# Per-field gather schedule for the embedding prefetch, with new step tables for the GpSimd shuffles and linear products

A Trainium2 kernel in raw Bass, reviewed for correctness before it was run.

## The reference

~~~python
import numpy as np
import jax
import jax.numpy as jnp
def _softmax(x, axis=-1):
    return jax.nn.softmax(x, axis=axis)
def _gelu(x):
    return jax.nn.gelu(x, approximate=True)
def _silu(x):
    return jax.nn.silu(x)
def _sigmoid(x):
    return jax.nn.sigmoid(x)
def _layernorm(x, axis=-1, eps=1e-05):
    m = jnp.mean(x, axis=axis, keepdims=True)
    v = jnp.var(x, axis=axis, keepdims=True)
    return (x - m) / jnp.sqrt(v + eps)
def _scatter_add(tgt, idx, src, axis=0):
    return tgt.at[idx].add(src)
def _segment_sum(src, seg, n):
    return jax.ops.segment_sum(src, seg, n)
kernel_name = 'mk_rec_standalone_d1_rec_r8_1d18ba'
def setup_inputs(seed: int=0):
    np.random.seed(seed)
    _w = jnp.asarray
    def _rec_inputs():
        import jax
        import jax.numpy as jnp
        _rk = jax.random.key(seed)
        r_X = jax.random.randint(jax.random.fold_in(_rk, 1), (2048, 39), 0, 1000, jnp.int32)
        return r_X
    r_X = _rec_inputs()
    def _L0_rec_setup():
        import jax, jax.numpy as jnp
        import numpy as np
        NUM_FIELDS = 39
        VOCAB_PER_FIELD = 1000
        EMB = 64
        HEADS = 2
        LAYERS = 3
        BATCH = 2048
        FLAT = NUM_FIELDS * EMB
        def _mhsa(x, Wq, Wk, Wv, Wr):
            B, n, D = x.shape
            dh = D // HEADS
            q = (x @ Wq).reshape(B, n, HEADS, dh)
            k = (x @ Wk).reshape(B, n, HEADS, dh)
            v = (x @ Wv).reshape(B, n, HEADS, dh)
            scores = jnp.einsum('bihd,bjhd->bhij', q, k)
            attn = jax.nn.softmax(scores, axis=-1)
            out = jnp.einsum('bhij,bjhd->bihd', attn, v).reshape(B, n, D)
            out = out + x @ Wr
            return jax.nn.relu(out)
        key = jax.random.key(seed)
        ks = jax.random.split(key, 12)
        X = jax.random.randint(ks[0], (BATCH, NUM_FIELDS), 0, VOCAB_PER_FIELD, dtype=jnp.int64 if jax.config.jax_enable_x64 else jnp.int32)
        emb_table = jax.random.normal(ks[1], (NUM_FIELDS * VOCAB_PER_FIELD, EMB), jnp.float32) * 0.05
        WQ = jax.random.normal(ks[2], (LAYERS, EMB, EMB), jnp.float32) * 0.05
        WK = jax.random.normal(ks[3], (LAYERS, EMB, EMB), jnp.float32) * 0.05
        WV = jax.random.normal(ks[4], (LAYERS, EMB, EMB), jnp.float32) * 0.05
        WR = jax.random.normal(ks[5], (LAYERS, EMB, EMB), jnp.float32) * 0.05
        W1 = jax.random.normal(ks[6], (FLAT, 512), jnp.float32) * 0.02
        b1 = jnp.zeros((512,), jnp.float32)
        W2 = jax.random.normal(ks[7], (512, 256), jnp.float32) * 0.02
        b2 = jnp.zeros((256,), jnp.float32)
        W3 = jax.random.normal(ks[8], (256, 1), jnp.float32) * 0.02
        b3 = jnp.zeros((1,), jnp.float32)
        Wlin = jax.random.normal(ks[9], (FLAT, 1), jnp.float32) * 0.02
        return {'X': X, 'emb_table': emb_table, 'WQ': WQ, 'WK': WK, 'WV': WV, 'WR': WR, 'W1': W1, 'b1': b1, 'W2': W2, 'b2': b2, 'W3': W3, 'b3': b3, 'Wlin': Wlin}
    _L0_rec_all = _L0_rec_setup()
    _L0_rec_in = {k: v for k, v in _L0_rec_all.items() if k in ('emb_table', 'WQ', 'WK', 'WV', 'WR', 'W1', 'b1', 'W2', 'b2', 'W3', 'b3', 'Wlin')}
    del _L0_rec_all
    return {'r_X': r_X, 'L0_rec_emb_table': _L0_rec_in['emb_table'], 'L0_rec_WQ': _L0_rec_in['WQ'], 'L0_rec_WK': _L0_rec_in['WK'], 'L0_rec_WV': _L0_rec_in['WV'], 'L0_rec_WR': _L0_rec_in['WR'], 'L0_rec_W1': _L0_rec_in['W1'], 'L0_rec_b1': _L0_rec_in['b1'], 'L0_rec_W2': _L0_rec_in['W2'], 'L0_rec_b2': _L0_rec_in['b2'], 'L0_rec_W3': _L0_rec_in['W3'], 'L0_rec_b3': _L0_rec_in['b3'], 'L0_rec_Wlin': _L0_rec_in['Wlin']}
def reference(r_X, L0_rec_emb_table, L0_rec_WQ, L0_rec_WK, L0_rec_WV, L0_rec_WR, L0_rec_W1, L0_rec_b1, L0_rec_W2, L0_rec_b2, L0_rec_W3, L0_rec_b3, L0_rec_Wlin):
    import jax
    import jax.numpy as jnp
    def _L0_rec_ref(X, emb_table, WQ, WK, WV, WR, W1, b1, W2, b2, W3, b3, Wlin):
        import jax, jax.numpy as jnp
        import numpy as np
        NUM_FIELDS = 39
        VOCAB_PER_FIELD = 1000
        EMB = 64
        HEADS = 2
        LAYERS = 3
        BATCH = 2048
        FLAT = NUM_FIELDS * EMB
        def _mhsa(x, Wq, Wk, Wv, Wr):
            B, n, D = x.shape
            dh = D // HEADS
            q = (x @ Wq).reshape(B, n, HEADS, dh)
            k = (x @ Wk).reshape(B, n, HEADS, dh)
            v = (x @ Wv).reshape(B, n, HEADS, dh)
            scores = jnp.einsum('bihd,bjhd->bhij', q, k)
            attn = jax.nn.softmax(scores, axis=-1)
            out = jnp.einsum('bhij,bjhd->bihd', attn, v).reshape(B, n, D)
            out = out + x @ Wr
            return jax.nn.relu(out)
        offsets = jnp.arange(NUM_FIELDS, dtype=X.dtype) * VOCAB_PER_FIELD
        embed_x = emb_table[X + offsets[None, :]]
        att = embed_x
        for i in range(LAYERS):
            att = _mhsa(att, WQ[i], WK[i], WV[i], WR[i])
        B = att.shape[0]
        att_output = jax.nn.relu(att.reshape(B, FLAT) @ Wlin)
        h = embed_x.reshape(B, FLAT)
        h = jax.nn.relu(h @ W1 + b1)
        h = jax.nn.relu(h @ W2 + b2)
        dnn_output = jax.nn.relu(h @ W3 + b3)
        return jax.nn.sigmoid(att_output + dnn_output)
    y = _L0_rec_ref(r_X, L0_rec_emb_table, L0_rec_WQ, L0_rec_WK, L0_rec_WV, L0_rec_WR, L0_rec_W1, L0_rec_b1, L0_rec_W2, L0_rec_b2, L0_rec_W3, L0_rec_b3, L0_rec_Wlin)
    return y
_drawn_inputs = setup_inputs
def setup_inputs(seed=0):
    import zlib
    import numpy as np
    out = dict(_drawn_inputs(seed))
    spreads = {'L0_rec_b1': (0.0, 0.8), 'L0_rec_b2': (0.0, 0.8)}
    factors = {'L0_rec_emb_table': 8.0,
     'L0_rec_WQ': 8.0,
     'L0_rec_WK': 8.0,
     'L0_rec_WV': 8.0,
     'L0_rec_WR': 8.0,
     'L0_rec_W1': 8.0,
     'L0_rec_W2': 8.0,
     'L0_rec_W3': 8.0,
     'L0_rec_Wlin': 8.0}
    for name, (base, spread) in spreads.items():
        noise = np.random.default_rng([zlib.crc32(name.encode()), seed]).standard_normal(out[name].shape)
        drawn = base * np.exp(spread * noise) if base else spread * noise
        out[name] = jnp.asarray(drawn.astype(out[name].dtype))
    for name, factor in factors.items():
        out[name] = (out[name] * factor).astype(out[name].dtype)
    return out
~~~

## The kernel before

This version passed the check below.

~~~python
from contextlib import ExitStack
import concourse.bass as bass
from concourse import mybir
F32 = mybir.dt.float32
F32R = mybir.dt.float32r
I32 = mybir.dt.int32
ALU = mybir.AluOpType
ACTF = mybir.ActivationFunctionType
AX = mybir.AxisListType
def autoint(nc, X, table, WQ, WK, WV, WR, W1, b1, W2, b2, W3, b3, Wlin, out):
    BATCH, F = X.shape
    VOCAB = table.shape[0] // F
    D = table.shape[1]
    L = WQ.shape[0]
    H = 2
    DH = D // H
    N1, N2 = W1.shape[1], W2.shape[1]
    TB = 128
    TILES = BATCH // TB
    NP = TB // 2
    UP = 8
    C = UP * F
    UL = NP // UP
    NU = L * UL
    TOTAL = TILES * NU
    XC = NP * F
    FC = (F + 1) // 2
    LASTW = (F - 2 * (FC - 1)) * D
    BK = 4
    NB = FC // BK
    ER = 10
    HF = H * F
    FOLDS = (F - 1).bit_length()
    KR = 64 + F
    W = 512
    KC = N1 // 128
    EAT = W - TB
    G = UP
    SR = 256
    YR = HF + D
    VS = 3
    PS = 2
    XS = 5
    EXP_AT, PV_AT, NEW_AT = 1, 2, 3
    LEAD = 2
    STEPS = TOTAL + NEW_AT + 1
    L1_STEPS = FC - 1
    H1T_AT = L1_STEPS
    L2_AT = H1T_AT + 1
    GAP = 2
    def chunk_step(t, n):
        return (t - 1) * NU + n - 3 if t > 1 else n + 1
    def chunk_at(s):
        t, n = ((s + 3) // NU + 1, (s + 3) % NU) if s > FC else (1, s - 1)
        return (t, n) if 0 < t < TILES and 0 <= n < FC else None
    def shuffle_step(t, k):
        return max(chunk_step(t, BK * k + BK - 1) + 1, (t - 1) * NU + UL + 1 + k)
    ctx = ExitStack()
    with ctx:
        def sb(name, shape, dt=F32):
            return ctx.enter_context(nc.sbuf_tensor(name, shape, dt))
        def bank(name):
            return ctx.enter_context(nc.psum_tensor(name, [128, W], F32))
        def sem(name):
            return ctx.enter_context(nc.semaphore(name))
        ident = sb("ident", [128, 128])
        ones_c = sb("ones_c", [128, 1])
        w_hi = sb("w_hi", [128, L, 3 * 128], F32R)
        w_lo = sb("w_lo", [128, L, 3 * 128], F32R)
        w1 = sb("w1", [128, FC, N1])
        w2 = sb("w2", [128, KC, N2])
        b1_b = sb("b1_b", [128, N1])
        b2_b = sb("b2_b", [128, N2])
        w3_b = sb("w3_b", [128, N2])
        b3_b = sb("b3_b", [128, 1])
        wl_in = sb("wl_in", [F, 2, D])
        wl = sb("wl", [128, F])
        idx_in = sb("idx_in", [128, TILES, F], I32)
        f_off = sb("f_off", [128, F], I32)
        idx_t = sb("idx_t", [128, 2, F], I32)
        emb = sb("emb", [128, ER, 2 * D])
        embT = sb("embT", [128, 2, FC, TB])
        xs = sb("xs", [128, L + 1, XC])
        x_hi = sb("x_hi", [128, XS, C], F32R)
        x_lo = sb("x_lo", [128, XS, C], F32R)
        w_all = embT[:, 1].rearrange("q c b -> q (c b)")[:, 0:L * (3 * 128 + D)].rearrange("q (l c) -> q l c", l=L)
        yv = sb("yv", [128, L, UP, YR])
        v_sb = sb("v_sb", [KR, VS, H, G, DH])
        v_x = sb("v_x", [KR, VS, G, DH])
        mx = sb("mx", [KR, G, H])
        sd = sb("sd", [KR, G, H, F])
        pe_sb = sb("pe_sb", [KR, G, H, F])
        den = sb("den", [KR, G, H])
        rd = sb("rd", [KR, G, H])
        pn = sb("pn", [KR, PS, G, H, 64])
        pt = sb("pt", [KR, G, 2, F])
        red = sb("red", [128, TILES * NP])
        w_in = red[0:D, 0:2 * L * D].rearrange("q (k d) -> q k d", d=D)
        wT = red[0:D, 2 * L * D:4 * L * D].rearrange("q (k d) -> q k d", d=D)
        h1 = sb("h1", [128, N1])
        h1T = sb("h1T", [128, KC, 128])
        h2 = sb("h2", [128, N2])
        h2w = sb("h2w", [128, N2])
        dnn = sb("dnn", [128, TILES])
        att_o = sb("att_o", [128, TILES])
        dnn_o = sb("dnn_o", [128, TILES])
        tot = sb("tot", [128, TILES])
        y_out = sb("y_out", [TILES, 128])
        X0, X1, Ob, Mb = (bank(n) for n in ("X0", "X1", "Ob", "Mb"))
        XB = [X0, X1]
        SV = ctx.enter_context(nc.psum_tensor("SV", [128, 4 * W], F32))
        sv_regions = SV[0:KR, :].rearrange("q (g w) -> q g w", w=SR)
        sv_scores = sv_regions[:, :, 0:HF].rearrange("q g (h f) -> q g h f", f=F)
        sv_values = sv_regions[:, :, HF:HF + D].rearrange("q g (h c) -> q h g c", c=DH)
        ld_w = sem("ld_w")
        ld_i = sem("ld_i")
        ld_d = sem("ld_d")
        pre_pool = sem("pre_pool")
        pre_dve = sem("pre_dve")
        pre_pe = sem("pre_pe")
        weights_ready = sem("weights_ready")
        idx_ready = sem("idx_ready")
        idx_copied = sem("idx_copied")
        gathered = [sem(f"gathered{k}") for k in range(ER)]
        first_tr_ps = sem("first_tr_ps")
        first_embT = sem("first_embT")
        tr_ps = sem("tr_ps")
        embT_ready = sem("embT_ready")
        shuffled = sem("shuffled")
        l1_ps = sem("l1_ps")
        h1_ready = sem("h1_ready")
        h1T_ps = sem("h1T_ps")
        h1T_ready = sem("h1T_ready")
        l2_ps = sem("l2_ps")
        h2_ready = sem("h2_ready")
        h2w_ready = sem("h2w_ready")
        lin_step = sem("lin_step")
        red_done = sem("red_done")
        red_last = sem("red_last")
        dchain = sem("dchain")
        xh_ready = sem("xh_ready")
        xl_ready = sem("xl_ready")
        y_ps = sem("y_ps")
        y_ready = sem("y_ready")
        sv_ps = sem("sv_ps")
        v_ready = sem("v_ready")
        v_moved = [sem(f"v_moved{k}") for k in range(VS)]
        mx_ready = sem("mx_ready")
        sd_ready = sem("sd_ready")
        e_ready = sem("e_ready")
        den_ready = sem("den_ready")
        rd_ready = sem("rd_ready")
        pn_ready = sem("pn_ready")
        t_ps = sem("t_ps")
        pt_ready = sem("pt_ready")
        o_ps = sem("o_ps")
        x_new = sem("x_new")
        fin_pe = sem("fin_pe")
        fin_dve = sem("fin_dve")
        fin_act = sem("fin_act")
        stored = sem("stored")
        LD_W = 16 * (2 + 2 * L + 2 * L + 2)
        LD_D = 16 * 7
        block = ctx.enter_context(nc.Block())
        def half(tile, j):
            return tile[:, j * (G // 2):(j + 1) * (G // 2)].rearrange("q g h f -> q (g h f)")
        def landed(t, n):
            done = sum(16 * min(2, F - 2 * m) for m in range(n % ER, n + 1, ER))
            return t * sum(16 * min(2, F - 2 * m) for m in range(n % ER, FC, ER)) + done
        def chunk_count(t, n):
            return (t - 1) * FC + n + 1
        def layer_of(u):
            return (u % NU) // UL
        def tile_step(s):
            return s // NU, s % NU
        def layer_cols(u):
            return slice((u % UL) * C, (u % UL + 1) * C)
        def x_pair(u, e, p):
            at = (u % UL) * C + p * F
            return xs[64 * e:64 * e + D, layer_of(u), at:at + F]
        def at_least(eng, semaphore, value):
            if value > 0:
                eng.wait_ge(semaphore, value)
        @block.sync
        def _(sp):
            sp.dma_start(idx_in[:], X.rearrange("(t p) f -> p t f", p=TB)).then_inc(ld_i, 16)
            sp.dma_start(w_in[:, 0:L, :], WQ.rearrange("l d c -> d l c")).then_inc(ld_w, 16)
            sp.dma_start(w_in[:, L:2 * L, :], WK.rearrange("l d c -> d l c")).then_inc(ld_w, 16)
            sp.wait_ge(pre_pool, 1)
            for l in range(L):
                for e in range(2):
                    lo = 64 * e
                    sp.dma_start(w_all[lo:lo + D, l, 256 + lo:256 + lo + D], WR[l]).then_inc(ld_w, 16)
                    sp.dma_start(w_all[lo:lo + D, l, 384:384 + D], WV[l]).then_inc(ld_w, 16)
            for e in range(2):
                sp.dma_start(wl_in[:, e, :], Wlin.rearrange("(f d) o -> f (d o)", f=F)).then_inc(ld_w, 16)
            sp.dma_start(w1[:, 0:FC - 1, :],
                         W1[0:(FC - 1) * 128, :].rearrange("(c p) n -> p c n", p=128)).then_inc(ld_d, 16)
            sp.dma_start(w1[0:LASTW, FC - 1, :], W1[(FC - 1) * 128:, :]).then_inc(ld_d, 16)
            sp.dma_start(w2[:], W2.rearrange("(c p) n -> p c n", p=128)).then_inc(ld_d, 16)
            sp.dma_start(b1_b[:], b1[None, :].to_broadcast([128, N1])).then_inc(ld_d, 16)
            sp.dma_start(b2_b[:], b2[None, :].to_broadcast([128, N2])).then_inc(ld_d, 16)
            sp.dma_start(w3_b[:], W3.rearrange("n o -> o n").to_broadcast([128, N2])).then_inc(ld_d, 16)
            sp.dma_start(b3_b[:], b3[None, :].to_broadcast([128, 1])).then_inc(ld_d, 16)
            for u in range(TOTAL):
                sp.wait_ge(v_ready, u + 1)
                for b in range(2):
                    lo, hi = 64 * b, 64 * (1 - b)
                    sp.dma_start(v_x[hi:hi + F, u % VS, :, :], v_sb[lo:lo + F, u % VS, 1 - b, :, :]).then_inc(v_moved[u % VS], 16)
            sp.wait_ge(fin_act, 1)
            sp.dma_start(out.rearrange("(t p) o -> t (p o)", p=128), y_out[:]).then_inc(stored, 16)
            sp.wait_ge(stored, 16)
        def shuffle(eng, t, k, e, odd):
            n = BK - 1 if odd and k == NB - 1 else BK
            src = embT[64 * odd:64 * odd + D, t % 2, k * BK:k * BK + n, NP * e:NP * (e + 1)]
            dst = xs[64 * e:64 * e + D, 0, :].rearrange("q (p f) -> q f p", f=F)
            f0 = 2 * BK * k + odd
            return eng.tensor_copy(dst[:, f0:f0 + 2 * (n - 1) + 1:2, :], src)
        @block.gpsimd
        def _(pool):
            nc.gpsimd.memset(w_all, 0.0).then_inc(pre_pool, 1)
            nc.gpsimd.iota(f_off[:], pattern=[[VOCAB, F]], base=0, channel_multiplier=0).then_inc(pre_pool, 1)
            nc.gpsimd.memset(ident[:], 0.0).then_inc(pre_pool, 1)
            pool.wait_ge(pre_pool, 3)
            nc.gpsimd.affine_select(out=ident[:], in_=ident[:], compare_op=ALU.not_equal, fill=1.0, base=0,
                                    pattern=[[-1, 128]], channel_multiplier=1).then_inc(pre_pool, 1)
            nc.gpsimd.memset(pn[:], 0.0).then_inc(pre_pool, 1)
            def gather(t, n):
                if n == 0:
                    nc.gpsimd.tensor_copy(idx_t[:, t % 2, :], idx_in[:, t, :]).then_inc(idx_copied, 1)
                    pool.wait_ge(idx_copied, t + 1)
                before = t * FC + n - ER
                if 0 <= before < FC:
                    pool.wait_ge(first_tr_ps, before // BK + 1)
                elif before >= FC:
                    pool.wait_ge(tr_ps, before - FC + 1)
                for f in range(2 * n, min(2 * n + 2, F)):
                    nc.gpsimd.indirect_dma_start(
                        out=emb[:, n % ER, f % 2 * D:(f % 2 + 1) * D], out_offset=None, in_=table,
                        in_offset=bass.IndirectOffsetOnAxis(ap=idx_t[:, t % 2, f:f + 1], axis=0),
                    ).then_inc(gathered[n % ER], 16)
            def shuffle_for(t, k):
                pool.wait_ge(embT_ready, (t - 1) * FC + BK * (k + 1))
                pool.wait_ge(sv_ps, 2 * ((t - 1) * NU + UL))
                pool.wait_ge(xl_ready, (t - 1) * NU + UL)
                for e in range(2):
                    for odd in range(2):
                        pool.wait_ge(shuffled, t * NB * 4 + k * 4 + e * 2 + odd)
                        shuffle(nc.gpsimd, t, k, e, odd).then_inc(shuffled, 1)
                pool.wait_ge(shuffled, t * NB * 4 + k * 4 + 4)
            def lin(t, k):
                n_steps = (t * UL + k) * FOLDS
                pool.wait_ge(x_new, t * NU + (L - 1) * UL + k + 1)
                prod = xs[:, L, k * C:(k + 1) * C].rearrange("p (n f) -> p n f", f=F)
                nc.gpsimd.tensor_tensor(prod, prod, wl[:, None, :].to_broadcast([128, UP, F]),
                                        ALU.mult).then_inc(lin_step, 1)
                n, done = F, 1
                while n > 1:
                    half = (n + 1) // 2
                    pool.wait_ge(lin_step, n_steps + done)
                    at = t * NP + k * UP
                    dst = red[:, at:at + UP] if n == 2 else prod[:, :, 0:n - half]
                    a, b = prod[:, :, 0:n - half], prod[:, :, half:n]
                    if n == 2:
                        a, b = a.rearrange("p n o -> p (n o)"), b.rearrange("p n o -> p (n o)")
                    nc.gpsimd.tensor_tensor(dst, a, b, ALU.add).then_inc(red_done if n == 2 else lin_step, 1)
                    n, done = half, done + 1
                pool.wait_ge(red_done, t * UL + k + 1)
            pool.wait_ge(idx_ready, 1)
            for n in range(FC):
                gather(0, n)
            for s in range(TOTAL):
                t, ts = tile_step(s)
                at_least(pool, sv_ps, 2 * s)
                if s == 0:
                    pool.wait_ge(first_tr_ps, NB)
                for ahead in range(s - 1 + GAP if s > 1 else 0, s + GAP if s else 0):
                    if chunk_at(ahead):
                        pool.wait_ge(gathered[chunk_at(ahead)[1] % ER], landed(*chunk_at(ahead)))
                for k in range(NB):
                    if t + 1 < TILES and s == shuffle_step(t + 1, k):
                        shuffle_for(t + 1, k)
                unit = s - NEW_AT - 1
                if unit >= 0 and layer_of(unit) == L - 1:
                    lin(unit // NU, unit % UL)
                for ahead in range(s + GAP if s else 0, s + GAP + 1):
                    if chunk_at(ahead):
                        gather(*chunk_at(ahead))
            for unit in range(TOTAL - NEW_AT - 1, TOTAL - 1):
                lin(unit // NU, unit % UL)
        @block.tensor
        def _(pe):
            pe.wait_ge(pre_pool, 5)
            pe.wait_ge(ld_w, LD_W)
            for k in range(2 * L):
                nc.tensor.transpose(X0[0:D, k * D:(k + 1) * D], w_in[:, k, :], ident[0:D, 0:D])
            nc.tensor.transpose(X1[0:128, 0:F], wl_in[:].rearrange("f e d -> f (e d)"),
                                ident[0:F, 0:F]).then_inc(pre_pe, 1)
            pe.wait_ge(pre_dve, 1)
            for l in range(L):
                for h in range(H):
                    for e in range(2):
                        last = nc.tensor.matmul([Ob, Mb][h][64 * e:64 * e + D, l * D:(l + 1) * D],
                                                wT[DH * h:DH * (h + 1), L + l, :],
                                                wT[DH * h:DH * (h + 1), l, :], start=True, stop=True)
            last.then_inc(pre_pe, 1)
            pe.wait_ge(weights_ready, 1)
            pe.wait_ge(ld_d, LD_D)
            def first_embedding(k):
                at_least(pe, first_embT, k)
                for c in range(BK):
                    n = k * BK + c
                    w = LASTW if n == FC - 1 else 128
                    pe.wait_ge(gathered[n % ER], landed(0, n))
                    last = nc.tensor.transpose(Mb[0:w, c * 128:(c + 1) * 128], emb[:, n % ER, 0:w], ident[:])
                last.then_inc(first_tr_ps, 1)
            def embedding(t, n):
                w = LASTW if n == FC - 1 else 128
                pe.wait_ge(gathered[n % ER], landed(t, n))
                at_least(pe, embT_ready, chunk_count(t, n) - 1)
                nc.tensor.transpose(Ob[0:w, EAT:EAT + TB], emb[:, n % ER, 0:w], ident[:]).then_inc(tr_ps, 1)
            def dense(t, s):
                if s < L1_STEPS:
                    if s == 0:
                        at_least(pe, h2_ready, t)
                    for n in ([0, 1] if s == 0 else [s + 1]):
                        w = LASTW if n == FC - 1 else 128
                        last = nc.tensor.matmul(Mb[:], embT[0:w, t % 2, n, :], w1[0:w, n, :],
                                                start=(n == 0), stop=(n == FC - 1))
                    if s == L1_STEPS - 1:
                        last.then_inc(l1_ps, 1)
                elif s == H1T_AT:
                    pe.wait_ge(h1_ready, t + 1)
                    for c in range(KC):
                        last = nc.tensor.transpose(Mb[:, c * 128:(c + 1) * 128], h1[:, c * 128:(c + 1) * 128], ident[:])
                    last.then_inc(h1T_ps, 1)
                elif s < L2_AT + 2:
                    pe.wait_ge(h1T_ready, t + 1)
                    for c in range((s - L2_AT) * (KC // 2), (s - L2_AT + 1) * (KC // 2)):
                        last = nc.tensor.matmul(Mb[:, 0:N2], h1T[:, c, :], w2[:, c, :], start=(c == 0), stop=(c == KC - 1))
                    if s == L2_AT + 1:
                        last.then_inc(l2_ps, 1)
            def product(out_ps, l, at, slot):
                nc.tensor.matmul(out_ps, w_hi[:, l, at:at + 128], x_lo[:, slot, :], start=True, stop=False)
                nc.tensor.matmul(out_ps, w_lo[:, l, at:at + 128], x_hi[:, slot, :], start=False, stop=False)
                return nc.tensor.matmul(out_ps, w_hi[:, l, at:at + 128], x_hi[:, slot, :], start=False, stop=True)
            def transposes(u, j):
                for g in range(G // 2):
                    last = nc.tensor.transpose(XB[j][0:KR, g * 128:g * 128 + KR],
                                               pn[:, u % PS, j * (G // 2) + g, :, :].rearrange("q h f -> q (h f)")[:, 0:KR],
                                               ident[0:KR, 0:KR])
                last.then_inc(t_ps, 1)
            def scores(u):
                l = layer_of(u)
                for j in range(2):
                    at_least(pe, sd_ready, 2 * (u - 1) + j + 1)
                    for pp in range(2):
                        for e, b in ((0, 0), (1, 1), (0, 1), (1, 0)):
                            p = 4 * j + 2 * pp + b
                            at = ((2 * j + e) * 2 + pp) * SR
                            last = nc.tensor.matmul(SV[64 * b:64 * b + F, at:at + YR], x_pair(u, e, p),
                                                    yv[64 * e:64 * e + D, l, p, :],
                                                    start=True, stop=True, skip_group_check=True)
                    last.then_inc(sv_ps, 1)
            def attended(u):
                pe.wait_ge(v_moved[u % VS], 32 * (u // VS + 1))
                for p in range(UP):
                    j, pp, b = p // 4, p % 4 // 2, p % 2
                    if p % 4 == 0:
                        pe.wait_ge(pt_ready, 2 * u + j + 1)
                    for e in range(2):
                        g = (2 * j + e) * 2 + pp
                        for h in range(H):
                            lo, po = 64 * h, 64 * e + DH * h
                            v = v_sb[lo:lo + F, u % VS, h, g, :] if b == h else v_x[lo:lo + F, u % VS, g, :]
                            last = nc.tensor.matmul(Ob[po:po + DH, p * F:(p + 1) * F], v, pt[lo:lo + F, g, b, :],
                                                    start=False, stop=True, skip_group_check=True)
                last.then_inc(o_ps, 1)
            for k in range(NB):
                first_embedding(k)
            pe.wait_ge(first_embT, NB)
            for s in range(STEPS):
                t, ts = tile_step(s)
                u = s - PV_AT
                if s < TOTAL:
                    pe.wait_ge(xl_ready, s + 1)
                    for h in range(H):
                        at_least(pe, pt_ready, 2 * (u - 1) + h + 1)
                        product(XB[h][:, 0:C], layer_of(s), h * 128, s % XS).then_inc(y_ps, 1)
                    dense(t, ts)
                at_least(pe, x_new, min(u, TOTAL))
                if chunk_at(s):
                    embedding(*chunk_at(s))
                if 0 <= u < TOTAL:
                    if chunk_at(s - 1):
                        pe.wait_ge(embT_ready, chunk_count(*chunk_at(s - 1)))
                    product(Ob[:, 0:C], layer_of(u), 256, u % XS)
                    pe.wait_ge(pn_ready, u + 1)
                    for j in range(2):
                        pe.wait_ge(y_ready, min(2 * s + j + 1, 2 * TOTAL))
                        transposes(u, j)
                if s < TOTAL:
                    pe.wait_ge(y_ready, 2 * s + 2)
                    scores(s)
                if 0 <= u < TOTAL:
                    attended(u)
            pe.wait_ge(red_done, TILES * UL - 1)
            pe.wait_ge(red_last, 1)
            for t in range(TILES):
                for e in range(2):
                    lo = 64 * e
                    last = nc.tensor.matmul(X0[lo:lo + NP, t:t + 1], red[lo:lo + D, t * NP:(t + 1) * NP],
                                            ones_c[lo:lo + D, :], start=True, stop=True)
            last.then_inc(fin_pe, 1)
            pe.wait_ge(fin_dve, 2)
            nc.tensor.transpose(X1[0:TILES, 0:128], tot[:], ident[:]).then_inc(fin_pe, 1)
        @block.scalar
        def _(act):
            def first_embedding(k):
                act.wait_ge(first_tr_ps, k + 1)
                n = BK - 1 if k == NB - 1 else BK
                last = nc.scalar.copy(embT[:, 0, k * BK:k * BK + n, :].rearrange("q c b -> q (c b)"), Mb[:, 0:n * 128])
                if n < BK:
                    last = nc.scalar.copy(embT[0:LASTW, 0, k * BK + n, :], Mb[0:LASTW, n * 128:])
                last.then_inc(first_embT, 1)
            def evacuate_embedding(t, n):
                w = LASTW if n == FC - 1 else 128
                act.wait_ge(tr_ps, chunk_count(t, n))
                nc.scalar.copy(embT[0:w, t % 2, n, :], Ob[0:w, EAT:EAT + TB]).then_inc(embT_ready, 1)
            def split_high(u):
                if u % NU < UL:
                    act.wait_ge(shuffled, (u // NU + 1) * NB * 4)
                else:
                    act.wait_ge(x_new, u - UL + 1)
                at_least(act, o_ps, u - XS + 1)
                nc.scalar.copy(x_hi[:, u % XS, :], xs[:, layer_of(u), layer_cols(u)]).then_inc(xh_ready, 1)
            act.wait_ge(weights_ready, 1)
            for k in range(NB):
                first_embedding(k)
            for u in range(LEAD):
                split_high(u)
            for s in range(STEPS):
                t, ts = tile_step(s)
                u = s - NEW_AT
                if 0 <= u < TOTAL:
                    act.wait_ge(o_ps, u + 1)
                    if layer_of(u) == L - 1:
                        at_least(act, red_done, (u // NU - 1) * UL + u % UL + 1)
                    nc.scalar.activation(xs[:, layer_of(u) + 1, layer_cols(u)], Ob[:, 0:C], ACTF.Relu).then_inc(x_new, 1)
                if chunk_at(s - 1):
                    evacuate_embedding(*chunk_at(s - 1))
                if s < TOTAL:
                    at_least(act, sv_ps, 2 * s)
                    for h in range(H):
                        act.wait_ge(y_ps, 2 * s + h + 1)
                        nc.scalar.copy(yv[:, layer_of(s), :, h * F:(h + 1) * F],
                                       XB[h][:, 0:C].rearrange("q (p f) -> q p f", f=F)).then_inc(y_ready, 1)
                u = s - EXP_AT
                if 0 <= u < TOTAL:
                    at_least(act, pn_ready, u)
                    for j in range(2):
                        act.wait_ge(sd_ready, 2 * u + j + 1)
                        nc.scalar.activation(half(pe_sb, j), half(sd, j), ACTF.Exp).then_inc(e_ready, 1)
                if s + LEAD < TOTAL:
                    split_high(s + LEAD)
                if s < TOTAL and ts == H1T_AT:
                    act.wait_ge(h1T_ps, t + 1)
                    nc.scalar.activation(h1T[:].rearrange("q k b -> q (k b)"), Mb[:], ACTF.Relu).then_inc(h1T_ready, 1)
                u = s - PV_AT
                if 0 <= u < TOTAL:
                    at_least(act, o_ps, u)
                    for j in range(2):
                        act.wait_ge(t_ps, 2 * u + j + 1)
                        nc.scalar.copy(pt[:, j * (G // 2):(j + 1) * (G // 2), :, :].rearrange("q g b f -> q (g b) f"),
                                       XB[j][0:KR, :].rearrange("q (n f) -> q n f", f=64)[:, :, 0:F]).then_inc(pt_ready, 1)
            act.wait_ge(fin_pe, 2)
            nc.scalar.activation(y_out[:], X1[0:TILES, 0:128], ACTF.Sigmoid).then_inc(fin_act, 1)
        @block.vector
        def _(dve):
            nc.vector.memset(SV[:], 0.0)
            nc.vector.memset(ones_c[:], 1.0)
            dve.wait_ge(ld_i, 16)
            dve.wait_ge(pre_pool, 2)
            nc.vector.tensor_tensor(idx_in[:], idx_in[:],
                                    f_off[:, None, :].to_broadcast([128, TILES, F]), ALU.add).then_inc(idx_ready, 1)
            dve.wait_ge(pre_pe, 1)
            nc.vector.tensor_copy(wl[:], X1[:, 0:F])
            nc.vector.tensor_copy(red[0:D, 2 * L * D:4 * L * D], X0[0:D, 0:2 * L * D]).then_inc(pre_dve, 1)
            for l in range(L):
                nc.vector.tensor_copy(yv[:, l, :, HF:YR], w_all[:, l:l + 1, 384:384 + D].to_broadcast([128, UP, D]))
            dve.wait_ge(pre_pe, 2)
            for e in range(2):
                lo = 64 * e
                for h in range(H):
                    last = nc.vector.tensor_copy(
                        w_all[lo:lo + D, :, h * 128 + lo:h * 128 + lo + D],
                        [Ob, Mb][h][lo:lo + D, 0:L * D].rearrange("q (l d) -> q l d", l=L))
            last.then_inc(dchain, 1)
            dve.wait_ge(dchain, 1)
            nc.vector.tensor_copy(w_hi[:], w_all[:, :, 0:384]).then_inc(dchain, 1)
            dve.wait_ge(dchain, 2)
            nc.vector.tensor_tensor(w_lo[:], w_all[:, :, 0:384], w_hi[:], ALU.subtract).then_inc(weights_ready, 1)
            dve.wait_ge(ld_d, LD_D)
            def split_low(u):
                dve.wait_ge(xh_ready, u + 1)
                nc.vector.tensor_tensor(x_lo[:, u % XS, :], xs[:, layer_of(u), layer_cols(u)], x_hi[:, u % XS, :],
                                        ALU.subtract).then_inc(xl_ready, 1)
            for k in range(NB):
                dve.wait_ge(first_embT, k + 1)
                for e in range(2):
                    for odd in range(2):
                        shuffle(nc.vector, 0, k, e, odd).then_inc(shuffled, 1)
            for u in range(LEAD):
                split_low(u)
            for s in range(TOTAL):
                t, ts = tile_step(s)
                at_least(dve, o_ps, s - VS + 1)
                for j in range(2):
                    gs = slice(j * (G // 2), (j + 1) * (G // 2))
                    dve.wait_ge(sv_ps, 2 * s + j + 1)
                    nc.vector.tensor_reduce(mx[:, gs, :], sv_scores[:, gs], AX.X, ALU.max).then_inc(mx_ready, 1)
                    copied = nc.vector.tensor_copy(v_sb[:, s % VS, :, gs, :], sv_values[:, :, gs])
                    if j == 1:
                        copied.then_inc(v_ready, 1)
                    dve.wait_ge(mx_ready, 2 * s + j + 1)
                    at_least(dve, e_ready, 2 * (s - 1) + j + 1)
                    nc.vector.tensor_tensor(sd[:, gs], sv_scores[:, gs],
                                            mx[:, gs, :, None].to_broadcast([KR, G // 2, H, F]),
                                            ALU.subtract).then_inc(sd_ready, 1)
                if s + LEAD < TOTAL:
                    split_low(s + LEAD)
                dve.wait_ge(e_ready, 2 * s + 2)
                nc.vector.tensor_reduce(den[:], pe_sb[:], AX.X, ALU.add).then_inc(den_ready, 1)
                dve.wait_ge(den_ready, s + 1)
                nc.vector.reciprocal(rd[:], den[:]).then_inc(rd_ready, 1)
                dve.wait_ge(rd_ready, s + 1)
                at_least(dve, t_ps, 2 * (s - PS + 1))
                nc.vector.tensor_tensor(pn[:, s % PS, :, :, 0:F], pe_sb[:], rd[:, :, :, None].to_broadcast([KR, G, H, F]),
                                        ALU.mult).then_inc(pn_ready, 1)
                if ts == H1T_AT - 2:
                    dve.wait_ge(l1_ps, t + 1)
                    nc.vector.tensor_tensor(h1[:], Mb[:], b1_b[:], ALU.add).then_inc(h1_ready, 1)
                if ts == L2_AT:
                    dve.wait_ge(l2_ps, t + 1)
                    nc.vector.tensor_tensor(h2[:], Mb[:, 0:N2], b2_b[:], ALU.add).then_inc(h2_ready, 1)
                if ts == L2_AT + 1:
                    dve.wait_ge(h2_ready, t + 1)
                    nc.vector.scalar_tensor_tensor(out=h2w[:], in0=h2[:], scalar=0.0, in1=w3_b[:],
                                                   op0=ALU.max, op1=ALU.mult).then_inc(h2w_ready, 1)
                    dve.wait_ge(h2w_ready, t + 1)
                    nc.vector.tensor_reduce(dnn[:, t:t + 1], h2w[:], AX.X, ALU.add)
            dve.wait_ge(x_new, TOTAL)
            prod = xs[:, L, XC - C:].rearrange("p (n f) -> p n f", f=F)
            nc.vector.tensor_tensor(prod, prod, wl[:, None, :].to_broadcast([128, UP, F]), ALU.mult).then_inc(dchain, 1)
            dve.wait_ge(dchain, 3)
            nc.vector.tensor_reduce(red[:, TILES * NP - UP:], prod, AX.X, ALU.add).then_inc(red_last, 1)
            dve.wait_ge(fin_pe, 1)
            nc.vector.tensor_scalar(att_o[:], X0[:, 0:TILES], 0.0, None, ALU.max)
            nc.vector.tensor_scalar(dnn_o[:], dnn[:], b3_b[:, 0:1], 0.0, ALU.add, ALU.max).then_inc(fin_dve, 1)
            dve.wait_ge(fin_dve, 1)
            nc.vector.tensor_tensor(tot[:], att_o[:], dnn_o[:], ALU.add).then_inc(fin_dve, 1)
_INS = ["r_X", "L0_rec_emb_table", "L0_rec_WQ", "L0_rec_WK", "L0_rec_WV", "L0_rec_WR", "L0_rec_W1", "L0_rec_b1",
        "L0_rec_W2", "L0_rec_b2", "L0_rec_W3", "L0_rec_b3", "L0_rec_Wlin"]
def kernel(**inputs):
    import numpy as np
    import concourse.bacc as bacc
    from concourse.bass_utils import run_bass_kernel_spmd
    nc = bacc.Bacc("TRN2", target_bir_lowering=False, num_devices=1)
    arrays, args = {}, []
    for name in _INS:
        a = np.ascontiguousarray(inputs[name])
        arrays[name] = a
        args.append(nc.dram_tensor(name, a.shape, mybir.dt.from_np(a.dtype), kind="ExternalInput").ap())
    out = nc.dram_tensor("y", (inputs["r_X"].shape[0], 1), F32, kind="ExternalOutput").ap()
    autoint(nc, *args, out)
    r = run_bass_kernel_spmd(nc, [arrays], core_ids=[0])
    return r.results[0]["y"]
~~~

## The change

From tile 2 on, the change spreads the embedding gathers of a batch tile evenly over 24 steps, one or two fields at a time. Each of twenty in-flight fields gets its own completion semaphore. Tables fix when GpSimd gathers, shuffles and does the linear products, and the TensorE transpose step of each chunk is derived from the gather table. GpSimd is paced by `o_ps` instead of `sv_ps`, and waits for recent gathers only in steps where it also computes.

~~~diff
--- before.py
+++ after.py
@@ -1,4 +1,5 @@
+import itertools
 from contextlib import ExitStack
 import concourse.bass as bass
 from concourse import mybir
 F32 = mybir.dt.float32
@@ -46,16 +47,39 @@
     STEPS = TOTAL + NEW_AT + 1
     L1_STEPS = FC - 1
     H1T_AT = L1_STEPS
     L2_AT = H1T_AT + 1
-    GAP = 2
-    def chunk_step(t, n):
-        return (t - 1) * NU + n - 3 if t > 1 else n + 1
+    NEXT = 19
+    FIELDS_AT = [2, 1, 2, 1, 1, 2, 2, 2, 2, 1, 1, 1, 2, 2, 2, 2, 2, 1, 2, 2, 2, 1, 2, 1]
+    FIRST_FIELDS_AT = [9] + FIELDS_AT[5:6] * 8 + FIELDS_AT[9:18]
+    SHUFFLE_AT = {9: 0, 10: 1, 11: 2, 17: 3, 21: 4}
+    LIN_AT = {20: 0, 22: 1, 23: 2, 0: 3, 1: 4, 2: 5, 3: 6, 4: 7}
+    LIN_FROM = 20
+    LAG = NU - NEXT
+    GATHERED = list(itertools.accumulate(FIELDS_AT[NEXT:] + FIELDS_AT[:NEXT]))
+    FIRST_GATHERED = list(itertools.accumulate(FIRST_FIELDS_AT))
+    def chunk_steps(gathered, first, start):
+        steps = []
+        for n in range(FC):
+            ready = first + next(i for i, done in enumerate(gathered) if done >= min(2 * n + 2, F)) + 1
+            steps.append(max(ready, steps[-1] + 1 if steps else start))
+        return steps
+    CHUNK_STEPS = chunk_steps(GATHERED, -LAG, 2 - LAG)
+    FIRST_CHUNK_STEPS = chunk_steps(FIRST_GATHERED, 0, 0)
     def chunk_at(s):
-        t, n = ((s + 3) // NU + 1, (s + 3) % NU) if s > FC else (1, s - 1)
-        return (t, n) if 0 < t < TILES and 0 <= n < FC else None
-    def shuffle_step(t, k):
-        return max(chunk_step(t, BK * k + BK - 1) + 1, (t - 1) * NU + UL + 1 + k)
+        if s in FIRST_CHUNK_STEPS:
+            return 1, FIRST_CHUNK_STEPS.index(s)
+        for t in (s // NU + 1, s // NU + 2):
+            at = s - (t - 1) * NU
+            if 1 < t < TILES and at in CHUNK_STEPS:
+                return t, CHUNK_STEPS.index(at)
+        return None
+    def fields_at(s):
+        if s < len(FIRST_GATHERED):
+            return 1, range(FIRST_GATHERED[s] - FIRST_FIELDS_AT[s], FIRST_GATHERED[s])
+        t, i = (s + LAG) // NU + 1, (s + LAG) % NU
+        n = FIELDS_AT[s % NU]
+        return (t, range(GATHERED[i] - n, GATHERED[i])) if 1 < t < TILES else (t, range(0))
     ctx = ExitStack()
     with ctx:
         def sb(name, shape, dt=F32):
             return ctx.enter_context(nc.sbuf_tensor(name, shape, dt))
@@ -120,9 +144,9 @@
         pre_pe = sem("pre_pe")
         weights_ready = sem("weights_ready")
         idx_ready = sem("idx_ready")
         idx_copied = sem("idx_copied")
-        gathered = [sem(f"gathered{k}") for k in range(ER)]
+        gathered = [sem(f"gathered{k}") for k in range(2 * ER)]
         first_tr_ps = sem("first_tr_ps")
         first_embT = sem("first_embT")
         tr_ps = sem("tr_ps")
         embT_ready = sem("embT_ready")
@@ -163,11 +187,11 @@
         LD_D = 16 * 7
         block = ctx.enter_context(nc.Block())
         def half(tile, j):
             return tile[:, j * (G // 2):(j + 1) * (G // 2)].rearrange("q g h f -> q (g h f)")
-        def landed(t, n):
-            done = sum(16 * min(2, F - 2 * m) for m in range(n % ER, n + 1, ER))
-            return t * sum(16 * min(2, F - 2 * m) for m in range(n % ER, FC, ER)) + done
+        def landed(eng, t, f):
+            at = f % (2 * ER)
+            eng.wait_ge(gathered[at], 16 * (t * len(range(at, F, 2 * ER)) + f // (2 * ER) + 1))
         def chunk_count(t, n):
             return (t - 1) * FC + n + 1
         def layer_of(u):
             return (u % NU) // UL
@@ -224,22 +248,22 @@
             pool.wait_ge(pre_pool, 3)
             nc.gpsimd.affine_select(out=ident[:], in_=ident[:], compare_op=ALU.not_equal, fill=1.0, base=0,
                                     pattern=[[-1, 128]], channel_multiplier=1).then_inc(pre_pool, 1)
             nc.gpsimd.memset(pn[:], 0.0).then_inc(pre_pool, 1)
-            def gather(t, n):
-                if n == 0:
+            def gather(t, f):
+                n = f // 2
+                if f == 0:
                     nc.gpsimd.tensor_copy(idx_t[:, t % 2, :], idx_in[:, t, :]).then_inc(idx_copied, 1)
                     pool.wait_ge(idx_copied, t + 1)
                 before = t * FC + n - ER
-                if 0 <= before < FC:
+                if f % 2 == 0 and 0 <= before < FC:
                     pool.wait_ge(first_tr_ps, before // BK + 1)
-                elif before >= FC:
+                elif f % 2 == 0 and before >= FC:
                     pool.wait_ge(tr_ps, before - FC + 1)
-                for f in range(2 * n, min(2 * n + 2, F)):
-                    nc.gpsimd.indirect_dma_start(
-                        out=emb[:, n % ER, f % 2 * D:(f % 2 + 1) * D], out_offset=None, in_=table,
-                        in_offset=bass.IndirectOffsetOnAxis(ap=idx_t[:, t % 2, f:f + 1], axis=0),
-                    ).then_inc(gathered[n % ER], 16)
+                nc.gpsimd.indirect_dma_start(
+                    out=emb[:, n % ER, f % 2 * D:(f % 2 + 1) * D], out_offset=None, in_=table,
+                    in_offset=bass.IndirectOffsetOnAxis(ap=idx_t[:, t % 2, f:f + 1], axis=0),
+                ).then_inc(gathered[f % (2 * ER)], 16)
             def shuffle_for(t, k):
                 pool.wait_ge(embT_ready, (t - 1) * FC + BK * (k + 1))
                 pool.wait_ge(sv_ps, 2 * ((t - 1) * NU + UL))
                 pool.wait_ge(xl_ready, (t - 1) * NU + UL)
@@ -266,29 +290,29 @@
                     nc.gpsimd.tensor_tensor(dst, a, b, ALU.add).then_inc(red_done if n == 2 else lin_step, 1)
                     n, done = half, done + 1
                 pool.wait_ge(red_done, t * UL + k + 1)
             pool.wait_ge(idx_ready, 1)
-            for n in range(FC):
-                gather(0, n)
+            for f in range(F):
+                gather(0, f)
+            pool.wait_ge(first_tr_ps, NB)
             for s in range(TOTAL):
                 t, ts = tile_step(s)
-                at_least(pool, sv_ps, 2 * s)
-                if s == 0:
-                    pool.wait_ge(first_tr_ps, NB)
-                for ahead in range(s - 1 + GAP if s > 1 else 0, s + GAP if s else 0):
-                    if chunk_at(ahead):
-                        pool.wait_ge(gathered[chunk_at(ahead)[1] % ER], landed(*chunk_at(ahead)))
-                for k in range(NB):
-                    if t + 1 < TILES and s == shuffle_step(t + 1, k):
-                        shuffle_for(t + 1, k)
-                unit = s - NEW_AT - 1
-                if unit >= 0 and layer_of(unit) == L - 1:
-                    lin(unit // NU, unit % UL)
-                for ahead in range(s + GAP if s else 0, s + GAP + 1):
-                    if chunk_at(ahead):
-                        gather(*chunk_at(ahead))
-            for unit in range(TOTAL - NEW_AT - 1, TOTAL - 1):
-                lin(unit // NU, unit % UL)
+                at_least(pool, o_ps, s - PV_AT)
+                for f in fields_at(s)[1]:
+                    gather(fields_at(s)[0], f)
+                shuffles = ts in SHUFFLE_AT and t + 1 < TILES
+                lin_tile = t if ts >= LIN_FROM else t - 1
+                lins = ts in LIN_AT and lin_tile >= 0
+                if shuffles or lins:
+                    for back in range(min(4, s + 1)):
+                        for f in fields_at(s - back)[1]:
+                            landed(pool, fields_at(s - back)[0], f)
+                if shuffles:
+                    shuffle_for(t + 1, SHUFFLE_AT[ts])
+                if lins:
+                    lin(lin_tile, LIN_AT[ts])
+            for k in range(LIN_AT[0], UL - 1):
+                lin(TILES - 1, k)
         @block.tensor
         def _(pe):
             pe.wait_ge(pre_pool, 5)
             pe.wait_ge(ld_w, LD_W)
@@ -310,14 +334,16 @@
                 at_least(pe, first_embT, k)
                 for c in range(BK):
                     n = k * BK + c
                     w = LASTW if n == FC - 1 else 128
-                    pe.wait_ge(gathered[n % ER], landed(0, n))
+                    for f in range(2 * n, min(2 * n + 2, F)):
+                        landed(pe, 0, f)
                     last = nc.tensor.transpose(Mb[0:w, c * 128:(c + 1) * 128], emb[:, n % ER, 0:w], ident[:])
                 last.then_inc(first_tr_ps, 1)
             def embedding(t, n):
                 w = LASTW if n == FC - 1 else 128
-                pe.wait_ge(gathered[n % ER], landed(t, n))
+                for f in range(2 * n, min(2 * n + 2, F)):
+                    landed(pe, t, f)
                 at_least(pe, embT_ready, chunk_count(t, n) - 1)
                 nc.tensor.transpose(Ob[0:w, EAT:EAT + TB], emb[:, n % ER, 0:w], ident[:]).then_inc(tr_ps, 1)
             def dense(t, s):
                 if s < L1_STEPS:
~~~

## The check

The check is the build for the chip, then a run in the instruction-level simulator with its race detector on. The run must end, and the outputs must be finite and agree with the reference within bounds. The ways it can end:

A. it passes
B. a data race: two accesses to the same memory (SBUF, PSUM or DRAM) that nothing orders, a PSUM bank conflict among them
C. a semaphore race: a wait that different increments can meet, or an increment or clear that is not ordered with a wait and can change what the wait sees
D. deadlock or hang: instructions wait on each other for ever, whether the build finds the cycle, the simulator stops, or the run times out
E. NaN or inf turns up in an output or on the way
F. wrong values: finite, but they differ from the reference by more than the check allows
G. a read of memory that was never written or still holds another tile's data, or an access out of bounds
H. the build refuses the kernel: no space, an operand or instruction that the hardware rules do not allow, or a check of the builder such as low-precision accumulation
I. the chip stops the program with an error

## The review, before the run

**Tables.** `FIELDS_AT` has 24 entries with sum 39. `FIRST_FIELDS_AT` is 9 + 8·2 + 14 = 39 over 18 steps. `fields_at` covers tile 1 in steps 0–17, is empty at 18, and starts tile 2 at step 19 with `range(0, 2)`. The rotation by `NEXT` matches `GATHERED[i] - n`. Tile 15 ends at step 354, and later steps give `range(0)`.

**Chunk steps.** `FIRST_CHUNK_STEPS` is 1..20. `CHUNK_STEPS` is [-3,-2,-1,0,1,3,4,6,7,8,9,10,12,13,14,15,16,17,19,20]. It is strictly increasing, and the next tile starts at relative step 21, so no step holds two chunks. `tr_ps` and `embT_ready` therefore still count chunks in order. Every chunk is transposed at least one step after its last field is issued.

**Semaphores `gathered[f % 20]`.** Residues 0–18 serve two fields per tile and residue 19 serves one, which `len(range(at, F, 2 * ER))` reproduces. The previous DMA on a semaphore belongs to the chunk ten earlier, or to an older one for field 19. The even-field wait on `first_tr_ps` or `tr_ps` means TensorE has already waited for it. An odd field follows its even field on the same queue. No two DMAs on one semaphore are in flight together. GpSimd's own `landed` waits look back four steps, at most eight fields, so no residue is reused in that window.

**`emb` slots.** The same wait orders write after read and write after write. Example: the even field of (t, n=10) is issued at relative step 7 and its slot was transposed at -3. For n=19 the steps are 18 and 8.

**`idx_t`.** The copy for tile t comes before that tile's slot wait. `gather(t-1, 38)` has already waited for the transpose of chunk (t-1, 9), so all gathers of t-2 have landed. For t=2, `pool.wait_ge(first_tr_ps, NB)` covers tile 0.

**Bank `Ob`.** `embedding` waits for the previous evacuation through `embT_ready` and for `x_new`. A step after a chunk with no new chunk still waits on `chunk_at(s - 1)` before `product(Ob...)`. Gaps in the chunk sequence are harmless.

**`embT`.** The last evacuation of a tile is at step 21, and TensorE waits for it before the tile's `dense` begins at 24. Writes for tile t start at ACT step (t-2)·24+22. `dense(t-2)` last read `embT` at ts 18, and ACT has already seen all of t-2's shuffles through `split_high`.

**Shuffles.** Steps 9, 10, 11, 17 and 21 keep k in order, so the chained counter `shuffled` stays valid. `shuffle_for` keeps its explicit `embT_ready`, `sv_ps` and `xl_ready` waits, so dropping the per-step `sv_ps` wait removes no needed edge.

**Least trusted place.** In tile 0, step 11 runs `shuffle_for(1, 2)`, which needs chunk 11. That chunk is transposed at TensorE step 12 and evacuated at ACT step 13, so GpSimd waits on the future. Up to there TensorE needs fields up to 23, issued by GpSimd step 8. TensorE step 14 needs fields 26 and 27, issued by step 11 ahead of the shuffle. ACT step 13 needs nothing later from GpSimd. This is a stall, not a cycle. The shuffle at 17 needs TensorE 16 (fields up to 31, GpSimd 13). The shuffle at 21 needs TensorE 20, and fields up to 38 are out by 17 or 18.

**Linear products.** k=0..7 run in order at 20, 22, 23, 0..4. The `x_new` they need comes from ACT steps 19..26 relative to their tile, each needing only gathers already issued. `lin_step` gains six per call, equal to `FOLDS`. The tail `range(3, 7)` leaves k=7 of tile 15 to VectorE, so `red_done` ends at 127, as TensorE expects. ACT's `red_done` wait at ts 19+k is met by GpSimd ts 4 at the latest.

**Pacing.** `o_ps >= s - 2` means TensorE finished step s-1, at least as strong as the old wait from step 3. Steps 1 and 2 only gather.

**Other.** Ten more semaphores stay below the 256 on the core, of which some are reserved. Operand shapes and arithmetic are unchanged, except that fields are issued singly.

Chances: A 0.91, B 0.025, C 0.02, D 0.025, E 0.002, F 0.008, G 0.003, H 0.006, I 0.001.

Forecast: A

## The result

The version passed the check. It also gave the right result on a Trainium2 chip.

## An earlier try

An earlier version of this change failed with a semaphore race:

~~~text
SemaphoreRace: Pool (I-1622) waits for semaphore $110 gathered1 >= 144, which can be met by Pool (I-1615) (incremented it to 144) and also by Pool (I-1618) (incremented it to 160): on hardware the wait may pass after either.
~~~

From that version to this one:

~~~diff
--- before.py
+++ after.py
@@ -145,7 +145,7 @@
         weights_ready = sem("weights_ready")
         idx_ready = sem("idx_ready")
         idx_copied = sem("idx_copied")
-        gathered = [sem(f"gathered{k}") for k in range(ER)]
+        gathered = [sem(f"gathered{k}") for k in range(2 * ER)]
         first_tr_ps = sem("first_tr_ps")
         first_embT = sem("first_embT")
         tr_ps = sem("tr_ps")
@@ -188,9 +188,9 @@
         block = ctx.enter_context(nc.Block())
         def half(tile, j):
             return tile[:, j * (G // 2):(j + 1) * (G // 2)].rearrange("q g h f -> q (g h f)")
-        def landed(t, n, fields=2):
-            done = sum(16 * min(2, F - 2 * m) for m in range(n % ER, n, ER)) + 16 * min(fields, F - 2 * n)
-            return t * sum(16 * min(2, F - 2 * m) for m in range(n % ER, FC, ER)) + done
+        def landed(eng, t, f):
+            at = f % (2 * ER)
+            eng.wait_ge(gathered[at], 16 * (t * len(range(at, F, 2 * ER)) + f // (2 * ER) + 1))
         def chunk_count(t, n):
             return (t - 1) * FC + n + 1
         def layer_of(u):
@@ -262,10 +262,7 @@
                 nc.gpsimd.indirect_dma_start(
                     out=emb[:, n % ER, f % 2 * D:(f % 2 + 1) * D], out_offset=None, in_=table,
                     in_offset=bass.IndirectOffsetOnAxis(ap=idx_t[:, t % 2, f:f + 1], axis=0),
-                ).then_inc(gathered[n % ER], 16)
-            def wait_landed(t, fields):
-                for f in fields:
-                    pool.wait_ge(gathered[f // 2 % ER], landed(t, f // 2, f % 2 + 1))
+                ).then_inc(gathered[f % (2 * ER)], 16)
             def shuffle_for(t, k):
                 pool.wait_ge(embT_ready, (t - 1) * FC + BK * (k + 1))
                 pool.wait_ge(sv_ps, 2 * ((t - 1) * NU + UL))
@@ -306,9 +303,9 @@
                 lin_tile = t if ts >= LIN_FROM else t - 1
                 lins = ts in LIN_AT and lin_tile >= 0
                 if shuffles or lins:
-                    for back in range(4):
-                        if s >= back:
-                            wait_landed(*fields_at(s - back))
+                    for back in range(min(4, s + 1)):
+                        for f in fields_at(s - back)[1]:
+                            landed(pool, fields_at(s - back)[0], f)
                 if shuffles:
                     shuffle_for(t + 1, SHUFFLE_AT[ts])
                 if lins:
@@ -338,12 +335,14 @@
                 for c in range(BK):
                     n = k * BK + c
                     w = LASTW if n == FC - 1 else 128
-                    pe.wait_ge(gathered[n % ER], landed(0, n))
+                    for f in range(2 * n, min(2 * n + 2, F)):
+                        landed(pe, 0, f)
                     last = nc.tensor.transpose(Mb[0:w, c * 128:(c + 1) * 128], emb[:, n % ER, 0:w], ident[:])
                 last.then_inc(first_tr_ps, 1)
             def embedding(t, n):
                 w = LASTW if n == FC - 1 else 128
-                pe.wait_ge(gathered[n % ER], landed(t, n))
+                for f in range(2 * n, min(2 * n + 2, F)):
+                    landed(pe, t, f)
                 at_least(pe, embT_ready, chunk_count(t, n) - 1)
                 nc.tensor.transpose(Ob[0:w, EAT:EAT + TB], emb[:, n % ER, 0:w], ident[:]).then_inc(tr_ps, 1)
             def dense(t, s):
~~~

## Which parts matter

Each of these was run through the same check:

- the change without its part at lines 228 to 241 (from `def gather(t, n):`) of the kernel before: failed with a semaphore race ("SemaphoreRace: PE (I-8135) waits for semaphore $109 gathered0 >= 16, which can be met by Pool (I-1247) (incremented it to 16) and also by Pool (I-1250) (incremented it to 32): on hardware the wait may pass after either.")

## Why

**One semaphore per field in flight decides the case.** Each gather now ends in `.then_inc(gathered[f % (2 * ER)], 16)`. With `F` = 39, residues 0 to 18 serve two fields per tile and residue 19 serves one. The wait value `16 * (t * len(range(at, F, 2 * ER)) + f // (2 * ER) + 1)` counts exactly that.

The previous use of a residue is ten chunks earlier, or for field 19 the previous tile's field 19. Before the even field of a chunk, GpSimd waits on `first_tr_ps` or `tr_ps` for the chunk ten earlier. TensorE raised that count only after its own `landed` waits on that chunk's fields. GpSimd issues the odd field after the same wait. So when a DMA starts on a residue, the earlier one has been waited for.

**The earlier try shows the slip.** It kept ten semaphores, `gathered[n % ER]`, and GpSimd waited for single fields. Slot 1 takes chunks 1 and 11, four fields, 64 counts a tile. The reported value 144 is 2·64 + 16, the first field of chunk 1 of tile 2, which is field 2. The tables issue fields 2 and 3 together in step 20, and `LIN_AT` has 20, so GpSimd waits at once. Field 3 raises the same semaphore: the tool names the increments to 144 and to 160. The final version puts fields 2 and 3 on separate semaphores.

The run with the old `gather` restored fails by the same rule. There fields 0 and 1 both raise `gathered[0]`, to 16 and 32, while TensorE's `landed(pe, 0, 0)` waits for 16. The kernel before also put both fields on one semaphore, but waited only for the chunk's full total, which no partial set of increments reaches.

The page "DMA: Bandwidth & Descriptors" of the Trainium skill gives the reason. A DMA's sixteen increments come from engines that finish independently, so a second DMA's early increments can fill the count of the first.

**Look-back waits.** `for back in range(min(4, s + 1)):` covers at most eight fields after the first steps. A residue returns nineteen fields later at the earliest (field 20, then field 0 of the next tile), so no later increment can meet these waits.

**Slots of `emb` and `idx_t`.** The same transpose wait orders a new gather behind the last read of its slot. Tile t's index copy follows `gather(t-1, 38)`, which waited for chunk 9 of tile t-1. By then all gathers of tile t-2 had landed.

**Waiting ahead.** In tile 0, GpSimd step 11 issues field 27 and then stops in `shuffle_for(1, 2)` on `embT_ready` for chunk 11. TensorE transposes that chunk in step 12, and ScalarE evacuates it in step 13. Those steps need only fields up to 25, issued by GpSimd step 9. The holders do not wait for the waiter, so this is a stall. A table that issued field 22 or 23 after that shuffle would close a cycle (not run).

**Order of shuffles and linear products.** `SHUFFLE_AT` and `LIN_AT` both rise in k, so the running counts of `shuffled` and `lin_step` stay exact. `shuffle_for` and `lin` keep their own waits, so pacing by `o_ps` removes no needed order.

**Not settled.** The earlier run prints one race, and other waits of that version may have been open too. No run changes the tables, the look-back of four steps or the `o_ps` pacing, so their closure rests on the counts above. No timing is shown.

## On a chip

A simulator pass covers the orders its race detector models; it does not show how the sixteen engines' increments interleave on silicon, which the Trainium skill's page "DMA: Bandwidth & Descriptors" describes as independent. The result states that this version also gave the right output on a Trainium2 chip, but no timing or repeated runs are shown.

## The review in hindsight

The forecast A was right. The deciding step was the paragraph on `gathered[f % 20]`, with its sentence "No two DMAs on one semaphore are in flight together." That is the property the earlier try and the run without the new `gather` both lack. The review reached it by counting residues and following the slot wait back to TensorE's own waits.

One phrase is loose: "An odd field follows its even field on the same queue." A shared queue does not order the completion of two DMAs. What closes the odd field is that GpSimd's wait on `first_tr_ps` or `tr_ps` stands in program order before both issues, and that TensorE had waited for both older fields. The review stated the second half, so its conclusion stands.

It named the step-11 shuffle as the least trusted place and closed it with correct step numbers. Both failing runs had a different semaphore layout and ended in a semaphore race; for the layout of this version the review gave that ending 0.02, and the pass does not contradict it.

## What to carry to other kernels

When a change splits a wait on a group of DMAs into waits on single DMAs, check that each single DMA has its own semaphore among those in flight together. A total over all DMAs in flight can be safe on a shared semaphore, while a partial count is not, because increments of a later DMA can meet it. Then find the wait that stands before the next DMA on the same semaphore and check that it implies the earlier one was waited for.
